# A change to a kernel

A Trainium2 kernel in raw Bass. Each change is traced through the code before it is run; then its result is given, and at the end why.

## The inputs

From the reference program:

~~~python
kernel_name = 'mk_sandwich_d1_jaxref_r8_1482c4'
_drawn_inputs = setup_inputs
def setup_inputs(seed: int=0):
    np.random.seed(seed)
    _w = jnp.asarray
    def _L0_attn_setup():
        import jax, jax.numpy as jnp
        import numpy as np
        B, N, E = (2, 256, 256)
        H, D = (16, 128)
        BASE = 10000.0
        def rope(t, offset=0):
            d = t.shape[-1]
            pos = jnp.arange(t.shape[1], dtype=jnp.float32) + offset
            inv = BASE ** (-jnp.arange(0, d, 2, dtype=jnp.float32) / d)
            ang = pos[:, None] * inv[None, :]
            cos = jnp.cos(ang)[None, :, None, :]
            sin = jnp.sin(ang)[None, :, None, :]
            t1, t2 = (t[..., :d // 2], t[..., d // 2:])
            return jnp.concatenate([t1 * cos - t2 * sin, t2 * cos + t1 * sin], axis=-1)
        key = jax.random.key(seed)
        ks = jax.random.split(key, 6)
        s = lambda k, shape, fan: jax.random.normal(k, shape, jnp.float32) / np.sqrt(fan)
        return {'x': jax.random.normal(ks[0], (B, N, E), jnp.float32), 'Wq': s(ks[1], (H * D, E), E), 'Wkv': s(ks[2], (2 * D, E), E), 'Wkvh': s(ks[3], (2 * H, E), E), 'Wg': s(ks[4], (2 * H, E), E), 'Wout': s(ks[5], (E, H * D), H * D)}
    _L0_attn_in = _L0_attn_setup()
    def _L0_ffn_setup():
        import jax, jax.numpy as jnp
        import numpy as np
        GROUP_SIZE = 64
        def ternary_quant(w_fp32, g=GROUP_SIZE):
            w = w_fp32.astype(jnp.bfloat16)
            w_g = w.reshape(-1, g)
            scale = jnp.clip(jnp.mean(jnp.abs(w_g), axis=-1, keepdims=True), 1e-08, None)
            q = jnp.clip(jnp.round(w_g / scale), -1, 1)
            w_hat = (q * scale).reshape(w.shape)
            return w + jax.lax.stop_gradient(w_hat - w)
        def rms_norm(x):
            eps = jnp.finfo(x.dtype).eps.astype(jnp.float32)
            xf = x.astype(jnp.float32)
            inv = jax.lax.rsqrt(jnp.mean(xf * xf, axis=-1, keepdims=True) + eps)
            return (xf * inv).astype(x.dtype)
        key = jax.random.key(seed)
        k1, k2, k3 = jax.random.split(key, 3)
        B, S, D = (2, 256, 256)
        H = 4 * D
        x = jax.random.normal(k1, (B, S, D), dtype=jnp.float32).astype(jnp.bfloat16)
        w_gate_up = jax.random.normal(k2, (2 * H, D), dtype=jnp.float32) * 0.02
        w_proj = jax.random.normal(k3, (D, H), dtype=jnp.float32) * 0.02
        return {'x': x, 'w_gate_up': w_gate_up, 'w_proj': w_proj}
    _L0_ffn_in = _L0_ffn_setup()
    _d = {'L0_attn_x': _L0_attn_in['x'], 'L0_attn_Wq': _L0_attn_in['Wq'], 'L0_attn_Wkv': _L0_attn_in['Wkv'], 'L0_attn_Wkvh': _L0_attn_in['Wkvh'], 'L0_attn_Wg': _L0_attn_in['Wg'], 'L0_attn_Wout': _L0_attn_in['Wout'], 'L0_ffn_w_gate_up': _L0_ffn_in['w_gate_up'], 'L0_ffn_w_proj': _L0_ffn_in['w_proj']}
    _x0 = _d['L0_attn_x']
    _d['L0_attn_x'] = jax.random.normal(jax.random.fold_in(jax.random.key(seed), 1), (16, 256, 256), dtype=_x0.dtype)
    del _x0
    return _d
def setup_inputs(seed=0):
    import zlib
    import numpy as np
    out = dict(_drawn_inputs(seed))
    spreads = {}
    factors = {}
    for name, (base, spread) in spreads.items():
        noise = np.random.default_rng([zlib.crc32(name.encode()), seed]).standard_normal(out[name].shape)
        drawn = base * np.exp(spread * noise) if base else spread * noise
        out[name] = jnp.asarray(drawn.astype(out[name].dtype))
    for name, factor in factors.items():
        out[name] = (out[name] * factor).astype(out[name].dtype)
    return out
~~~

## The kernel

This version passes the check below. Parts that the changes do not touch are left out, as marked.

~~~python
from contextlib import ExitStack
import numpy as np
import concourse.bass as bass
from concourse import mybir
F32 = mybir.dt.float32
F32R = mybir.dt.float32r
BF16 = mybir.dt.bfloat16
ACT = mybir.ActivationFunctionType
ALU = mybir.AluOpType
AX = mybir.AxisListType
P = 128
BATCH, N, E = 16, 256, 256
H, D = 16, 128
FF = 4 * E
GROUP = 64
LN_EPS = 1e-5
RMS_EPS = float(np.finfo(np.float32).eps)
ROPE_BASE = 10000.0
NT = N // P
ET = E // P
TILES = BATCH * NT
HP = 2
PAIRS = H // HP
STEPS = BATCH * PAIRS
FT = FF // P
MASKED = -1e30
ARENA = 15360
LAG = dict(project=0, cos=0, swap=0, key=0, rope=1, score=1, softmax=2, turn=3, value=4, out=5)
# ... lines 29 to 35 stand in the diff
             store=6, values=6, values_hi=7, values_lo=7, vh_late=7)
TAIL = dict(copy=5, stats=7, invert=9, norm_a=11, norm_b=12, add=14)
TAIL_LAST = dict(copy=5, stats=6, invert=6, norm_a=7, norm_b=7, add=7)
FLAG = dict(stats=0, norm=1, turn=1, up=2, sum=3, down=3, z=3, out=4)
FDRAIN = FLAG["out"]
FLEAD = 8
UNIT0 = dict(stats=-4, invert=-3, norm_a=-2, norm_b=-1, turn=0, split=0, split_lo=1, up=PAIRS + 1, multiply=PAIRS + 2)
FSTART = PAIRS + 1
FC = 2
WSTEP = dict(cast=5, sum=6, scale=7, above=9, below=10, decide=14, sign=16, change=17, finish=18, turn=23, copy=23,
             store_chunk=23, next_load=13)
CHUNKS = 6
ROUND = 2 * PAIRS
ROWS_STEP = 1
KH_LEAD = 2
PLACE_DVE = {PAIRS - 6: 0, PAIRS - 4: 1, PAIRS - 2: 2, PAIRS: 3}
PLACE_POOL = {PAIRS: 4, PAIRS + 1: 5}
def sandwich_kernel(nc, x, wq, wkv, wkvh, wg, wout, wgu, wproj, rope, out):
    ctx = ExitStack()
    with ctx:
        def sb(name, shape, dt=F32):
            return ctx.enter_context(nc.sbuf_tensor(name, shape, dt))
        def sem(name):
            return ctx.enter_context(nc.semaphore(name))
        X = sb("X", [P, TILES, E])
        wq_hi = sb("wq_hi", [P, ET, H, D], F32R)
        wq_lo = sb("wq_lo", [P, ET, H, D], F32R)
        wkv_hi = sb("wkv_hi", [P, ET, 2 * D], F32R)
        wkv_lo = sb("wkv_lo", [P, ET, 2 * D], F32R)
# ... lines 65 to 69 left out
        ident = sb("ident", [P, P])
# ... lines 71 to 75 left out
        moved = sb("moved", [P, NT * E])
# ... lines 77 to 79 left out
        vals_hi = [sb(f"vals_hi{i}", [P, NT, D], F32R) for i in range(2)]
        vals_lo = [sb(f"vals_lo{i}", [P, NT, D], F32R) for i in range(2)]
# ... lines 82 to 114 left out
        v_flat = carve(N)
        coef = carve(N)
# ... lines 117 to 179 left out
        x2_minus, x2_bias = small3[:, 40:42], small3[:, 42:44]
        z_minus, z_bias = small3[:, 44:46], small3[:, 46:48]
        minus_one = small3[:, 48:50]
        rows_dram = nc.dram_tensor("w_rows", [CHUNKS + 1, P, FF], F32, kind="Internal").ap()
        tern_dram = nc.dram_tensor("w_tern_t", [CHUNKS, P, FF // 2], F32, kind="Internal").ap()
        kh_dram = nc.dram_tensor("kh_rows", [BATCH, H, N], F32, kind="Internal").ap()
        psum = ctx.enter_context(nc.psum_tensor("psum", [P, 8, 512], F32))
        bank = [psum[:, i, :] for i in range(8)]
        Q_BANK, O_BANK, Y_BANK, F_BANK = bank[0], bank[5], bank[6], bank[7]
        S_BANK, PT_BANK = bank[1:3], bank[3:5]
        Z_BANK = [bank[4], bank[6]]
        heads = lambda ap, n: ap.rearrange("p (h n) -> p h n", n=n)
        by_rows = lambda rows, t: rows.rearrange("p t e -> p (t e)").rearrange("p (b k t c) -> p t k b c", b=4, k=ET, t=NT)[:, t]
        by_blocks = lambda x_tile: x_tile.rearrange("p (k b c) -> p k b c", k=ET, b=4)
        moved_in = moved[:, :].rearrange("p (a g c) -> p g a c", a=4, c=P // 4)
        turned_out = F_BANK.rearrange("p (g q a) -> p g a q", a=4, q=P // 4)
        consts = sem("consts")
        zeroed = sem("zeroed")
        tables_in = sem("tables_in")
        x_first, x_second, x_half, x_rest = (sem(f"x_{k}") for k in ("first", "second", "half", "rest"))
        w_in = {k: sem(f"w_in_{k}") for k in ("q0", "q1", "kv", "hg", "o")}
        w_turned, w_hi_done, w_lo_done = sem("w_turned"), sem("w_hi_done"), sem("w_lo_done")
        ln1_stats, ln1_aggr, ln1_eps, ln1_inv, ln1_biased, ln1_done = (
            sem(f"ln1_{k}") for k in ("stats", "aggr", "eps", "inv", "biased", "done"))
        xt_turned, xt_hi_done, xt_lo_done = sem("xt_turned"), sem("xt_hi_done"), sem("xt_lo_done")
        x_moved = sem("x_moved")
        kg_ready, k_swapped, k_cos_done, k_sin_done, k_ready = (
            sem(k) for k in ("kg_ready", "k_swapped", "k_cos_done", "k_sin_done", "k_ready"))
        gate_exp, gate_one, decay_done, coef_done, kvw_done, cum_done = (
# ... lines 209 to 215 stand in the diff
        ln2_done, x1_done = sem("ln2_done"), sem("x1_done")
        ln1_neg, ln2_neg = sem("ln1_neg"), sem("ln2_neg")
        last_lo_done = sem("last_lo_done")
        q_ready, q_swapped, q_cosined, q_sined, q_roped = (
            sem(k) for k in ("q_ready", "q_swapped", "q_cosined", "q_sined", "q_roped"))
        kh_in = [sem(f"kh_in{i}") for i in range(4)]
        k_scaled = sem("k_scaled")
        s_ready, s_max, p_exp, p_inv, p_ready = (
            sem(k) for k in ("s_ready", "s_max", "p_exp", "p_inv", "p_ready"))
        pt_ready, pt_hi_done, pt_lo_done, o_ready, o_hi_done, o_lo_done, y_added = (
            sem(k) for k in ("pt_ready", "pt_hi_done", "pt_lo_done", "o_ready", "o_hi_done", "o_lo_done", "y_added"))
        wt_rows, wt_in, wt_stored, wt_back = (sem(f"wt_{k}") for k in ("rows", "in", "stored", "back"))
        wt_cast, wt_summed, wt_scaled, wt_above, wt_compared, wt_decided, wt_signed, wt_changed, wt_done, wt_turned, wt_copied = (
            sem(f"wt_{k}") for k in ("cast", "summed", "scaled", "above", "compared", "decided", "signed", "changed", "done",
                                     "turned", "copied"))
        wgu_placed, wpr_placed = sem("wgu_placed"), sem("wpr_placed")
        x2_moved = sem("x2_moved")
        x2_stats, x2_aggr, x2_eps, x2_neg, x2_inv, x2_biased, x2_norm, x2_turned, x2_hi_done, x2_lo_done = (
            sem(f"x2_{k}") for k in ("stats", "aggr", "eps", "neg", "inv", "biased", "norm", "turned", "hi_done",
                                     "lo_done"))
        gate_ready, up_ready, gate_silu, h_ready, h_squared, ht_hi_done, ht_lo_done = (
            sem(k) for k in ("gate_ready", "up_ready", "gate_silu", "h_ready", "h_squared", "ht_hi_done", "ht_lo_done"))
        h_added, h_summed, sum_ready, z_floored, z_ready = (
            sem(k) for k in ("h_added", "h_summed", "sum_ready", "z_floored", "z_ready"))
        z_stats, z_aggr, z_eps, z_neg, z_inv, z_biased, z_norm, res_done = (
            sem(k) for k in ("z_stats", "z_aggr", "z_eps", "z_neg", "z_inv", "z_biased", "z_norm", "res_done"))
        tile_done = sem("tile_done")
        stored = [sem(f"stored{i}") for i in range(2)]
        block = ctx.enter_context(nc.Block())
        def at_least(eng, s, value):
            if not (isinstance(value, int) and value <= 0):
                eng.wait_ge(s, value)
# ... lines 248 to 252 left out
        def front_at(g0, s, stage):
            if g0 == 0 and FIRST.get(stage) == s:
                return PAIRS
            if g0 + 2 * PAIRS < STEPS and AHEAD.get(stage) == s:
                return g0 + 2 * PAIRS
            if 0 < g0 and g0 + PAIRS < STEPS and FRONT.get(stage) == s:
                return g0 + PAIRS
# ... lines 260 to 273 left out
        def chunks_done(c0, of=1):
# ... lines 275 to 311 left out
        FIRST_BANK = S_BANK[1]
# ... lines 313 to 334 left out
        def _(sp):
# ... lines 336 to 358 left out
                g = g0 + p
                if isinstance(g, int) and not g < STEPS:
                    return
                row = kh_flat[bass.ds(address(g * (H * N // PAIRS)), HP * N)]
                at_least(sp, k_scaled, g - 3)
                if p % PAIRS == 0:
                    sp.wait_ge(kh_stored, g * (16 // PAIRS) + 16)
                elif is_first(g, -1):
                    sp.wait_ge(kh_stored, 16)
                sp.dma_start(kh_all[p % 4], row.rearrange("(h n) -> h n", n=N).partition_broadcast(P))\
                  .then_inc(kh_in[p % 4], 16)
            def spread_blocks(rows, landed):
                flat = rows.rearrange("p t e -> p (t e)")
                for b in range(4):
                    sp.dma_start(moved[b * 32:(b + 1) * 32, :].rearrange("q (a g) -> q a g", a=4),
                                 flat[:, b * P:(b + 1) * P]).then_inc(landed, 16)
            def batch(g0, par, steps):
                for s in range(steps):
                    if isinstance(g0, int) and g0 == STEPS - PAIRS and s == 0:
                        sp.wait_ge(wt_in, 16 + 16 * CHUNKS)
                        sp.wait_ge(wt_stored, 16 + 16 * CHUNKS)
                        for c in range(CHUNKS):
                            sp.dma_start(w_final[c], tern_dram[c]).then_inc(wt_back, 16)
                    c0 = front_at(g0, s, "store")
                    if c0 is not None:
                        store_kh(c0, 1 - par)
                    if not is_first(g0, s) and not is_first(g0, s - 1):
                        spread_kh(g0, s + KH_LEAD)
                    c0 = front_at(g0, s, "move")
# ... lines 388 to 394 stand in the diff
                        if c < CHUNKS - ET:
                            o = o.rearrange("p (t e) -> p t e", e=E)
                        sp.dma_start(o, i_).then_inc(wt_rows, 16)
                    if isinstance(g0, int) and g0 == 0 and s == PAIRS - 1:
                        sp.wait_ge(w_turned, len(turns))
                        sp.dma_start(w_stage.rearrange("p (t e) -> p t e", e=E), gu_rows[0]).then_inc(wt_in, 16)
                        sp.dma_start(X[:, half:TILES, :], tile_rows[:, half:TILES, :]).then_inc(x_rest, 16)
                    c0 = chunk_at(g0, s, "next_load")
                    if c0 is not None:
                        rows = rows_flat[bass.ds(address(c0 * (P * FF // ROUND) + P * FF // 2), P * FF)]
                        sp.wait_ge(wt_rows, 16 * CHUNKS)
                        sp.dma_start(w_stage, rows.rearrange("(p f) -> p f", f=FF)).then_inc(wt_in, 16)
                    c0 = chunk_at(g0, s, "store_chunk")
                    if c0 is not None:
                        rows = tern_flat[bass.ds(address(c0 * (P * FF // 2 // ROUND) - P * FF // 4), P * FF // 2)]
                        sp.wait_ge(wt_copied, chunks_done(c0) + ROUND)
                        sp.dma_start(rows.rearrange("(p f) -> p f", f=FF // 2), w_turned_bf).then_inc(wt_stored, 16)
            store_kh(0, 0)
            for p in range(1, KH_LEAD + 2):
                spread_kh(0, p)
            sp.dma_start(X[:, 2 * NT:half, :], tile_rows[:, 2 * NT:half, :]).then_inc(x_half, 16)
            over_batches(sp, batch)
            out_rows = out.rearrange("b (t p) e -> p (b t) e", p=P)
            def move_x2(u):
                sp.wait_ge(x2_norm, u * NT + NT)
                sp.wait_ge(x2_turned, u)
                spread_blocks(x2_rows(u, u % 2), x2_moved)
            for u in range(1, 4):
                move_x2(u)
# ... lines 424 to 436 left out
        def _(pool):
            nc.gpsimd.memset(minus_half[:, :], -0.5).then_inc(zeroed, 1)
            nc.gpsimd.memset(ident[:, :], 0.0).then_inc(zeroed, 1)
# ... lines 440 to 444 left out
            for m in (ident, ident_bf):
# ... lines 446 to 593 left out
            def batch(g0, par, steps):
                for s in range(steps):
# ... lines 596 to 607 left out
                    c0 = front_at(g0, s, "invert")
# ... lines 609 to 613 left out
                    c0 = front_at(g0, s, "key_sin")
                    if c0 is not None:
                        key_sin(c0)
                    c0 = front_at(g0, s, "key_rope")
# ... lines 618 to 636 left out
        def _(pe):
            def three_passes(o, pairs_hi_lo, start=True, stop=True, skip=False):
                passes = [ab for ah, al, bh, bl in pairs_hi_lo for ab in ((ah, bh), (ah, bl), (al, bh))]
                for i, (a, b) in enumerate(passes):
                    last = nc.tensor.matmul(o, a, b, start=start and i == 0, stop=stop and i == len(passes) - 1,
                                            skip_group_check=skip)
                return last
            def keep_busy(b, count):
                for _ in range(count):
                    nc.tensor.transpose(b[:, 0:P], ident[:, :], ident[:, :])
            def turn_weight(i):
# ... lines 648 to 662 left out
                else:
                    blocks = [(b[:, (j * ET + t) * P:(j * ET + t + 1) * P],
                               stage_o[:, t, (what[1] + j) * D:(what[1] + j + 1) * D])
                              for j in range(2) for t in range(ET)]
                for o, i_ in blocks:
                    n = i_.shape[0]
                    last = nc.tensor.transpose(o, i_, ident[0:n, 0:n])
                last.then_inc(w_turned, 1)
            def turn_x(c0, par):
                at_least(pe, vh_copied, c0)
                if c0 == 0:
                    for t in range(NT):
                        pe.wait_ge(ln1_done, (t + 1) * (PAIRS // NT))
                        for k in range(ET):
                            last = nc.tensor.transpose(FIRST_BANK[:, k * N + t * P:k * N + (t + 1) * P],
                                                       xn[:, t, k * P:(k + 1) * P], ident[:, :])
                    last.then_inc(xt_turned, PAIRS)
                    return
                pe.wait_ge(ln1_done, c0 + PAIRS)
                for k in range(ET):
                    for t in range(NT):
                        last = nc.tensor.transpose(F_BANK[:, k * N + t * P:k * N + (t + 1) * P],
                                                   xn[:, t, k * P:(k + 1) * P], ident[:, :])
                last.then_inc(xt_turned, PAIRS)
            def project_keys(c0, par):
                pe.wait_ge(xt_lo_done, c0 + PAIRS)
                xs = [(xt_hi[par][:, k, :], xt_lo[par][:, k, :]) for k in range(ET)]
                three_passes(F_BANK[:, 0:N], [(wkv_hi[:, k, 0:D], wkv_lo[:, k, 0:D], *xs[k]) for k in range(ET)])
                three_passes(F_BANK[:, N:2 * N], [(whg_hi[:, k, :], whg_lo[:, k, :], *xs[k]) for k in range(ET)])\
                    .then_inc(kg_ready, PAIRS)
            def first_keys():
                halves = ((F_BANK[:, 0:N], wkv_hi, wkv_lo, slice(0, D)), (F_BANK[:, N:2 * N], whg_hi, whg_lo, slice(0, P)))
                pe.wait_ge(w_lo_done, 2)
                pe.wait_ge(xt_hi_done, PAIRS)
                for i, (o, hi, lo, c) in enumerate(halves):
                    for k in range(ET):
                        nc.tensor.matmul(o, hi[:, k, c], xt_hi[0][:, k, :], start=i == 0 and k == 0, stop=False,
                                         skip_group_check=True)
                        nc.tensor.matmul(o, lo[:, k, c], xt_hi[0][:, k, :], start=False, stop=False, skip_group_check=True)
                pe.wait_ge(xt_lo_done, PAIRS)
                for o, hi, _, c in halves:
                    for k in range(ET):
                        last = nc.tensor.matmul(o, hi[:, k, c], xt_lo[0][:, k, :], start=False, stop=k == ET - 1,
                                                skip_group_check=True)
                last.then_inc(kg_ready, PAIRS)
            def project_values(c0, par):
                if c0 > 0:
                    pe.wait_ge(cum_done, c0 + PAIRS)
                b = F_BANK if c0 else FIRST_BANK
                for t in range(NT):
                    last = three_passes(b[:, t * D:(t + 1) * D], [
                        (xt_hi[par][:, k, t * P:(t + 1) * P], xt_lo[par][:, k, t * P:(t + 1) * P],
                         wkv_hi[:, k, D:2 * D], wkv_lo[:, k, D:2 * D]) for k in range(ET)])
                last.then_inc(v_ready, PAIRS)
            def make_values(c0, par):
                pe.wait_ge(cum_done, c0 + PAIRS)
                three_passes(F_BANK[:, 0:N], [(wkv_hi[:, k, D:2 * D], wkv_lo[:, k, D:2 * D], xt_hi[par][:, k, :],
                                               xt_lo[par][:, k, :]) for k in range(ET)]).then_inc(v_made, PAIRS)
            def turn_values(c0, par):
                pe.wait_ge(v_taken, c0 - PAIRS)
                for t in range(NT):
# ... lines 724 to 732 stand in the diff
                for t in range(NT):
                    last = nc.tensor.transpose(F_BANK[:, t * 2 * H:(t + 1) * 2 * H], kv_cum[par][0:2 * H, t * P:(t + 1) * P],
                                               ident[0:2 * H, 0:2 * H])
                last.then_inc(vh_turned, PAIRS)
            def spread_first():
                pe.wait_ge(cum_done, PAIRS)
                for j in range(HP):
                    last = nc.tensor.matmul(S_BANK[0][:, j * N:(j + 1) * N], ident[0:2 * H, j:j + 1].to_broadcast([2 * H, P]),
                                            kv_cum[0][0:2 * H, :], start=True, stop=True, skip_group_check=True)
                last.then_inc(kh_spread, 1)
            def project(g0, par, s):
                at = pair_at(g0, s, LAG["project"])
                if at:
                    g, p, _ = at
                    if p == 0:
                        pe.wait_ge(xt_lo_done, g0 + PAIRS)
                    if g0 == 0:
                        pe.wait_ge(w_lo_done, 3 + p)
                    at_least(pe, q_swapped, g)
                    for j in range(HP):
                        h = p * HP + j
                        last = three_passes(Q_BANK[:, j * N:(j + 1) * N],
                                            [(wq_hi[:, k, h, :], wq_lo[:, k, h, :], xt_hi[par][:, k, :],
                                              xt_lo[par][:, k, :]) for k in range(ET)])
                    last.then_inc(q_ready, 1)
            def score(g0, par, s):
                at = pair_at(g0, s, LAG["score"])
                if at:
                    g, p, _ = at
# ... lines 762 to 773 left out
            def turn(g0, par, s):
                at = pair_at(g0, s, LAG["turn"])
                if at:
# ... lines 777 to 781 left out
                    for j in range(HP):
                        b = PT_BANK[j]
                        at_least(pe, pt_lo_done, head_count(g - 1, j))
                        nc.tensor.transpose(b[:, 0:P], tb[:, j, 2 * P:3 * P], ident[:, :])
                        nc.tensor.transpose(b[:, P:2 * P], tb[:, j, 0:P], ident[:, :])
                        nc.tensor.transpose(b[:, 2 * P:3 * P], tb[:, j, P:2 * P], ident[:, :]).then_inc(pt_ready, 1)
            def value(g0, par, s):
                at = pair_at(g0, s, LAG["value"])
                if at:
                    g, p, back = at
                    vh, vl, ph, pl = vals_hi[par ^ back], vals_lo[par ^ back], pt_hi[p % 2], pt_lo[p % 2]
# ... lines 793 to 799 left out
                    three_passes(O_BANK, [(vh[:, 0, :], vl[:, 0, :], ph[:, first], pl[:, first])], stop=False, skip=True)
                    three_passes(heads(O_BANK, N)[:, :, P:N], [(vh[:, 1, :], vl[:, 1, :], ph[:, second], pl[:, second])],
                                 start=False, skip=True).then_inc(o_ready, 1)
            def project_out(g0, par, s):
                at = pair_at(g0, s, LAG["out"])
                if at:
# ... lines 806 to 811 left out
                    for j in range(HP):
                        h = p * HP + j
                        for t in range(NT):
                            ts = slice(t * P, (t + 1) * P)
                            last = three_passes(Y_BANK[:, t * E:(t + 1) * E],
# ... lines 817 to 819 left out
                    last.then_inc(y_added, 1)
            def weights_turn(g0, s):
                c0 = chunk_at(g0, s, "turn")
                if c0 is not None:
                    b = F_BANK.bitcast(BF16)
                    pe.wait_ge(wt_done, chunks_done(c0))
                    pe.wait_ge(vh_copied, g0 + ROUND)
                    for a in range(FF // P):
                        last = nc.tensor.transpose(b[:, a * P:(a + 1) * P], w_tern[:, a * P:(a + 1) * P], ident_bf[:, :])
                    last.then_inc(wt_turned, ROUND)
            def up(u, i, c):
# ... lines 831 to 840 left out
                for half, gone in enumerate((gate_silu, h_ready)):
                    at_least(pe, gone, u * (FT // FC) + (c - 1))
                    for j in range(FC):
                        col = half * FF + (c * FC + j) * P
                        parts = [(k, part[i]) for k in range(ET) for part in (x2_hi, x2_lo)]
                        for n, (k, part) in enumerate(parts):
                            last = nc.tensor.matmul(bank[c % 2 * 2 + half][:, j * N:(j + 1) * N], wgu_t[:, k, col:col + P],
                                                    part[:, k, :], start=n == 0 and j == 0, stop=n == len(parts) - 1,
                                                    skip_group_check=True)
                    last.then_inc((gate_ready, up_ready)[half], 1)
            def turn_x2(u, i):
# ... lines 852 to 855 left out
                for k in range(ET):
                    for t in range(NT):
                        last = nc.tensor.transpose(F_BANK[:, k * N + t * P:k * N + (t + 1) * P],
                                                   x2_rows(u, i)[:, t, k * P:(k + 1) * P], ident[:, :])
                last.then_inc(x2_turned, 1)
            def sum_tiles(u, i):
                pe.wait_ge(h_summed, u + 1)
                at_least(pe, z_floored, u)
                for t in range(NT):
                    last = nc.tensor.matmul(O_BANK[:, t:t + 1], squares[i][:, 0, t * P:(t + 1) * P], ones[:, :],
                                            start=t == 0, stop=True, skip_group_check=True)
                last.then_inc(sum_ready, 1)
            def down(u, i):
                for c in range(FT // FC):
# ... lines 870 to 877 left out
                    for t in range(NT):
                        parts = [(f, part[i]) for f in range(c * FC, (c + 1) * FC) for part in (ht_hi, ht_lo)]
                        for n, (f, part) in enumerate(parts):
                            last = nc.tensor.matmul(Z_BANK[i][:, t * E:(t + 1) * E], part[:, f, t * P:(t + 1) * P],
                                                    wpr_t[:, f, :], start=c == 0 and t == 0 and n == 0, stop=f == FT - 1,
                                                    skip_group_check=True)
                last.then_inc(z_ready, 1)
            def step(u0, s):
# ... lines 886 to 898 left out
                at = unit_at(u0, s, FLAG["sum"])
# ... lines 900 to 904 left out
            def batch(g0, par, steps):
                for s in range(steps):
# ... lines 907 to 918 left out
                    c0 = front_at(g0, s, "vh_late")
                    if c0 is not None:
                        turn_vh(c0, 1 - par)
                    c0 = front_at(g0, s, "keys")
# ... lines 923 to 935 left out
                    c0 = front_at(g0, s, "turn")
                    if c0 == PAIRS:
                        turn_x(c0, 1 - par)
                    c0 = front_at(g0, s, "values")
                    if c0 is not None:
                        project_values(c0, 1 - par)
                    c0 = front_at(g0, s, "made")
                    if c0 is not None:
                        make_values(c0, 1 - par)
                    c0 = front_at(g0, s, "turned")
# ... lines 946 to 954 left out
            keep_busy(F_BANK, 9)
            turn_weight(0)
            keep_busy(F_BANK, 2)
            turn_weight(1)
            keep_busy(F_BANK, 3)
# ... lines 960 to 965 left out
        def _(act):
            def weight_hi(i):
# ... lines 968 to 970 left out
                nc.scalar.activation(o, view(bank[b]), ACT.Copy).then_inc(w_hi_done, 1)
# ... lines 972 to 977 left out
                    nc.scalar.activation(o, i_, ACT.Identity, bias=ln1_bias[:, t:t + 1],
                                         scale=ln1_rstd[:, t:t + 1]).then_inc(ln1_done, PAIRS // NT)
            def norm_y(c0, tiles):
                act.wait_ge(ln2_biased, c0 + PAIRS)
                act.wait_ge(x1_done, c0 + PAIRS)
                for t in tiles:
                    nc.scalar.activation(y_norm[:, t, :], y_sb[:, t, :], ACT.Identity, bias=ln2_bias[:, t:t + 1],
                                         scale=ln2_rstd[:, t:t + 1]).then_inc(ln2_done, PAIRS // NT)
            def split_x(c0, par):
                act.wait_ge(xt_turned, c0 + PAIRS)
                at_least(act, q_ready, c0 - PAIRS)
                nc.scalar.activation(xt_hi[par][:, :, :].rearrange("p k n -> p (k n)"), F_BANK if c0 else FIRST_BANK, ACT.Copy)\
                    .then_inc(xt_hi_done, PAIRS)
            def swap_keys(c0):
                act.wait_ge(gate_one, c0 + PAIRS)
                at_least(act, k_ready, c0)
                nc.scalar.activation(k_swap[0:D // 2, :], F_BANK[D // 2:D, 0:N], ACT.Copy).then_inc(k_swapped, PAIRS // 2)
                nc.scalar.activation(k_swap[D // 2:D, :], F_BANK[0:D // 2, 0:N], ACT.Copy).then_inc(k_swapped, PAIRS // 2)
            def gates(c0):
                act.wait_ge(kg_ready, c0 + PAIRS)
                nc.scalar.activation(F_BANK[2 * H:4 * H, N:2 * N], F_BANK[2 * H:4 * H, N:2 * N], ACT.Exp, scale=-1.0)\
                    .then_inc(gate_exp, PAIRS)
            def values_hi(c0, par):
                act.wait_ge(v_ready, c0 + PAIRS)
                at_least(act, o_ready, c0 - PAIRS)
                nc.scalar.activation(vals_hi[par][:, :, :].rearrange("p t d -> p (t d)"),
                                     (F_BANK if c0 else FIRST_BANK)[:, 0:N], ACT.Copy)\
                    .then_inc(v_hi_done, PAIRS)
# ... lines 1006 to 1012 stand in the diff
                nc.scalar.activation(y_sb.rearrange("p t e -> p (t e)"), Y_BANK, ACT.Copy).then_inc(y_copied, PAIRS)
            def swap(g0, s):
                at = pair_at(g0, s, LAG["swap"])
                if at:
                    g, p, _ = at
                    half = D // 2
                    act.wait_ge(q_cosined, g + 1)
                    at_least(act, q_roped, g - 1)
                    flat = q_swap[p % 2].rearrange("p h n -> p (h n)")
                    nc.scalar.activation(flat[0:half, :], Q_BANK[half:D, :], ACT.Copy)
                    nc.scalar.activation(flat[half:D, :], Q_BANK[0:half, :], ACT.Copy).then_inc(q_swapped, 1)
            def exponent(g0, s):
                at = pair_at(g0, s, LAG["softmax"])
                if at:
                    g, p, _ = at
                    tb = T[p % 2]
                    at_least(act, p_inv, g - 3)
                    for j in range(HP):
                        act.wait_ge(s_max, head_count(g, j))
                        nc.scalar.activation(tb[:, j, 0:2 * P], tb[:, j, 0:2 * P], ACT.Exp, scale=-1.0,
                                             bias=nmax[p % 4][:, 2 * j:2 * j + 1], accum_out=rsum[p % 4][:, 2 * j:2 * j + 1])
                        nc.scalar.activation(tb[:, j, 2 * P:3 * P], tb[:, j, 2 * P:3 * P], ACT.Exp, scale=-1.0,
                                             bias=nmax[p % 4][:, 2 * j + 1:2 * j + 2],
                                             accum_out=rsum[p % 4][:, 2 * j + 1:2 * j + 2]).then_inc(p_exp, 1)
            def split_pt(g0, par, s):
                at = pair_at(g0, s, LAG["turn"])
                if at:
                    g, p, back = at
                    vh = vh_col[par ^ back]
# ... lines 1042 to 1044 left out
                    for j in range(HP):
                        h, b = H + p * HP + j, PT_BANK[j]
                        act.wait_ge(pt_ready, head_count(g, j))
                        nc.scalar.activation(pt_hi[p % 2][:, j * N:(j + 1) * N], b[:, 0:N], ACT.Copy, scale=vh[:, 0, h:h + 1])
                        nc.scalar.activation(pt_hi[p % 2][:, HP * N + j * P:HP * N + (j + 1) * P], b[:, N:N + P], ACT.Copy,
                                             scale=vh[:, 1, h:h + 1]).then_inc(pt_hi_done, 1)
            def split_o(g0, s):
                at = pair_at(g0, s, LAG["value"])
                if at:
# ... lines 1054 to 1056 left out
                    nc.scalar.activation(o_hi[p % 2].rearrange("p h n -> p (h n)"), O_BANK, ACT.Copy).then_inc(o_hi_done, 1)
            def weights_cast(g0, s):
                c0 = chunk_at(g0, s, "cast")
                if c0 is not None:
                    act.wait_ge(wt_in, chunks_done(c0))
                    at_least(act, wt_done, chunks_done(c0) - ROUND)
                    nc.scalar.activation(w_bf, w_stage, ACT.Copy).then_inc(wt_cast, ROUND)
            def weights_copy(g0, s):
                c0 = chunk_at(g0, s, "copy")
                if c0 is not None:
                    act.wait_ge(wt_turned, chunks_done(c0))
                    nc.scalar.activation(w_turned_bf.bitcast(BF16), F_BANK.bitcast(BF16), ACT.Copy).then_inc(wt_copied, ROUND)
# ... lines 1069 to 1075 left out
            def high_hidden(u, i, c):
# ... lines 1077 to 1079 left out
                nc.scalar.activation(ht_hi[i][:, tiles, :], hid[i][:, tiles, :], ACT.Copy).then_inc(ht_hi_done, 1)
# ... lines 1081 to 1102 left out
            def split_x2(u, i):
# ... lines 1104 to 1107 left out
                nc.scalar.activation(x2_hi[i][:, :, :].rearrange("p k n -> p (k n)"), F_BANK, ACT.Copy)\
# ... lines 1109 to 1139 left out
            def batch(g0, par, steps):
                for s in range(steps):
                    exponent(g0, s)
                    first_silu(g0, s)
                    c0 = front_at(g0, s, "gates")
# ... lines 1145 to 1149 left out
                    c0 = front_at(g0, s, "values_hi")
                    if c0 is not None:
                        values_hi(c0, 1 - par)
# ... lines 1153 to 1161 left out
                    c0 = front_at(g0, s, "split")
                    if c0 is not None:
                        split_x(c0, 1 - par)
                    c0 = front_at(g0, s, "key_swap")
                    if c0 is not None:
                        swap_keys(c0)
                    for t, stage in enumerate(("norm_a", "norm_b")):
# ... lines 1169 to 1171 left out
                        c0 = front_at(g0, s, stage)
                        if c0 is not None:
                            norm_x(c0, (t,))
                    c0 = front_at(g0, s, "taken")
# ... lines 1176 to 1186 left out
                    if is_first(g0, s):
                        weight_hi(3)
                        values_hi(0, 0)
# ... lines 1190 to 1203 left out
        def _(dve):
# ... lines 1205 to 1234 left out
            def split_x(c0, par):
                dve.wait_ge(xt_hi_done, c0 + PAIRS)
                nc.vector.tensor_tensor(xt_lo[par][:, :, :].rearrange("p k n -> p (k n)"), F_BANK if c0 else FIRST_BANK,
# ... lines 1238 to 1240 left out
            def keys_cos(c0):
# ... lines 1242 to 1244 left out
                nc.vector.tensor_tensor(k_cos, F_BANK[:, 0:N], cosk, ALU.mult).then_inc(k_cos_done, PAIRS)
            def gates_one(c0):
                dve.wait_ge(gate_exp, c0 + PAIRS)
                at_least(dve, decay_done, c0)
                nc.vector.tensor_scalar(gate_e[rows, :], F_BANK[2 * H:4 * H, N:2 * N], 1.0, None, ALU.add)\
                    .then_inc(gate_one, PAIRS)
            def decay_rows(c0):
                return F_BANK[2 * H:4 * H, N:2 * N] if c0 else S_BANK[0][2 * H:4 * H, 0:N]
            def decays(c0, half):
                tokens = slice(half * P, (half + 1) * P)
                dve.wait_ge(gate_one, c0 + PAIRS)
                if half == 0:
                    if c0 == 0:
                        dve.wait_ge(w_lo_done, 2)
                    else:
                        dve.wait_ge(k_swapped, c0 + PAIRS)
                nc.vector.reciprocal(decay_rows(c0)[:, tokens], gate_e[rows, tokens]).then_inc(decay_done, PAIRS // 2)
            def coefs(c0):
                dve.wait_ge(decay_done, c0 + PAIRS)
                nc.vector.tensor_tensor_scan(coef[rows, :], ones[2 * H:4 * H, :].to_broadcast([2 * H, N]),
                                             decay_rows(c0), 1.0, ALU.mult, ALU.mult).then_inc(coef_done, PAIRS)
            def weigh_kv(c0):
                dve.wait_ge(coef_done, c0 + PAIRS)
                dve.wait_ge(k_swapped, c0 + PAIRS)
                nc.vector.tensor_tensor(F_BANK[rows, N + 1:2 * N], F_BANK[rows, N + 1:2 * N], coef[rows, 0:N - 1], ALU.mult)\
                    .then_inc(kvw_done, PAIRS)
            def sum_kv(c0, par):
                dve.wait_ge(kvw_done, c0 + PAIRS)
                at_least(dve, kh_stored, c0 * (16 // PAIRS) - 16)
# ... lines 1274 to 1279 stand in the diff
                                        vals_hi[par][:, :, :].rearrange("p t d -> p (t d)").bitcast(F32), ALU.subtract)\
                    .then_inc(v_lo_done, PAIRS)
            def copy_vh(c0, par):
                dve.wait_ge(vh_turned, c0 + PAIRS)
                dve.wait_ge(v_hi_done, c0 + PAIRS)
                at_least(dve, pt_hi_done, (c0 - PAIRS) * HP)
                first = N if c0 > PAIRS else 0
                nc.vector.tensor_copy(vh_col[par][:, :, :].rearrange("p t h -> p (t h)"), F_BANK[:, first:first + NT * 2 * H])\
                    .then_inc(vh_copied, PAIRS)
            def stats_y(c0):
                dve.wait_ge(y_copied, c0 + PAIRS)
                for t in range(NT):
                    nc.vector.bn_stats(ln2_stat[:, t, :], y_sb[:, t, :]).then_inc(ln2_stats, PAIRS // NT)
            def gather_y(c0):
                dve.wait_ge(ln2_stats, c0 + PAIRS)
                for t in range(NT):
                    nc.vector.bn_aggr(ln2_agg[:, t, :], ln2_stat[:, t, :]).then_inc(ln2_aggr, PAIRS // NT)
            def scale_first():
                dve.wait_ge(kh_spread, 1)
                dve.wait_ge(k_ready, PAIRS)
                nc.vector.tensor_tensor(k_head[0], keys[0].unsqueeze(1).to_broadcast([P, HP, N]), heads(S_BANK[0], N), ALU.mult)\
                    .then_inc(k_scaled, 1)
            def queries_cos(g0, s):
                at = pair_at(g0, s, LAG["cos"])
                if at:
                    g, p, _ = at
                    dve.wait_ge(q_ready, g + 1)
                    at_least(dve, q_roped, g - 1)
# ... lines 1308 to 1330 left out
            def split_pt(g0, par, s, j):
                at = pair_at(g0, s, LAG["turn"])
                if at:
                    g, p, back = at
                    vh, h, b = vh_col[par ^ back], H + p * HP + j, PT_BANK[j]
                    dve.wait_ge(pt_hi_done, head_count(g, j))
                    at_least(dve, o_ready, g - 1)
                    for t, (o, i) in enumerate(((slice(j * N, (j + 1) * N), slice(0, N)),
                                                (slice(HP * N + j * P, HP * N + (j + 1) * P), slice(N, N + P)))):
                        last = nc.vector.scalar_tensor_tensor(pt_lo[p % 2][:, o], b[:, i], vh[:, t, h:h + 1],
                                                              pt_hi[p % 2][:, o].bitcast(F32), ALU.mult, ALU.subtract)
                    last.then_inc(pt_lo_done, 1)
# ... lines 1343 to 1350 left out
            def weights_sum(g0, s):
                c0 = chunk_at(g0, s, "sum")
# ... lines 1353 to 1453 left out
            def split_x2(u, i):
                dve.wait_ge(x2_hi_done, u + 1)
                nc.vector.tensor_tensor(x2_lo[i][:, :, :].rearrange("p k n -> p (k n)"), F_BANK,
                                        x2_hi[i][:, :, :].rearrange("p k n -> p (k n)").bitcast(F32), ALU.subtract)\
                    .then_inc(x2_lo_done, 1)
            def step(u0, s):
# ... lines 1460 to 1466 left out
                at = unit_at(u0, s, FLAG["sum"])
# ... lines 1468 to 1478 left out
                        fold_squares(*at)
                at = unit_at(u0, s, FLAG["stats"])
                if at and at[0] > 0:
                    stats_x2(at[0])
                at = unit_at(u0, s, FLAG["turn"])
                if at and at[0] > 0:
                    turn_x2(at[0])
                at = unit_at(u0, s, FLAG["up"])
                if at:
                    multiply(*at, 2)
                at = unit_at(u0, s, FLAG["turn"])
                if at and at[0] > 0:
                    split_x2(*at)
                at = unit_at(u0, s, FLAG["z"])
                if at:
                    sum_floor(*at)
                at = unit_at(u0, s, FLAG["up"])
                if at:
                    add_squares(*at, 1)
                    multiply(*at, 3)
                    if last_unit(at[0]):
                        split_last(*at, 3)
                    add_squares(*at, 2)
            def batch(g0, par, steps):
                if isinstance(g0, int) and g0 == 0:
                    dve.wait_ge(x_second, 16)
                for s in range(steps):
                    weights_sum(g0, s)
                    weights_below(g0, s)
# ... lines 1508 to 1513 stand in the diff
                    c0 = front_at(g0, s, "split_lo")
                    if c0 is not None:
                        split_x(c0, 1 - par)
                    if first_unit_at(g0, s, "split_lo"):
                        split_x2(0, 0)
                    c0 = front_at(g0, s, "key_cos")
                    if c0 is not None:
                        keys_cos(c0)
                    for half, stage in enumerate(("decay_a", "decay_b")):
                        c0 = front_at(g0, s, stage)
                        if c0 is not None:
                            decays(c0, half)
                    c0 = front_at(g0, s, "coef")
                    if c0 is not None:
                        coefs(c0)
                    c0 = tail_at(g0, s, "stats")
                    if c0 is not None:
                        stats_y(c0)
                        gather_y(c0)
                    if is_first(g0, s - 2) or is_first(g0, s - 3):
                        queries_cos(g0, s)
                    invert_sums(g0, s)
                    c0 = front_at(g0, s, "gates_one")
                    if c0 is not None:
                        gates_one(c0)
                    for t, stage in enumerate(("stats_a", "stats_b")):
                        c0 = front_at(g0, s, stage)
                        if c0 is not None:
                            stats_x(c0, (t,))
                            if t == NT - 1:
                                gather_x(c0)
                    c0 = front_at(g0, s, "weigh")
                    if c0 is not None:
                        weigh_kv(c0)
                    c0 = front_at(g0, s, "sum")
                    if c0 is not None:
                        sum_kv(c0, 1 - par)
                    c0 = front_at(g0, s, "values_lo")
                    if c0 is not None:
                        values_lo(c0, 1 - par)
                    c0 = front_at(g0, s, "vh")
# ... lines 1555 to 1572 left out
                    c0 = front_at(g0, s, "vh_late")
                    if c0 is not None:
                        copy_vh(c0, 1 - par)
                    if is_first(g0, s):
                        values_lo(0, 0)
# ... lines 1578 to 1608 left out
def rope_tables():
    d = np.arange(0, D, 2, dtype=np.float32)
    inv = (ROPE_BASE ** (-d.astype(np.float64) / D)).astype(np.float32)
# ... lines 1612 to 1614 left out
    return np.stack([c, s, c / np.sqrt(D), s / np.sqrt(D)], axis=1).astype(np.float32)
# ... lines 1616 to 1627 left out
~~~

## The check

Each version is built for the chip and then run in the instruction-level simulator with its race detector on. The run must end, and the outputs must be finite and agree with the reference within bounds. A version can fail by a data race, a semaphore race, a deadlock, NaN or inf, wrong values, a read of memory that it has not written, or a refusal by the build. The simulator fills memory that was never written with NaN and refuses most reads of bytes that still belong to an earlier tile.

## Change 1, to the kernel above

~~~diff
--- before.py
+++ after.py
@@ -29,7 +29,7 @@
 DRAIN = LAG["out"] + 3
 VH_STEP = 1
 FRONT = dict(move=-1, turn=0, split=0, split_lo=1, keys=1, gates=2, gates_one=2, key_swap=2, key_cos=3, key_sin=3, key_rope=4,
-             decay_a=3, decay_b=4, coef=5, weigh=5, sum=5, store=6, made=5, taken=5, turned=6, values_hi=7, values_lo=7, vh=7)
+             decay_a=3, decay_b=4, coef=5, weigh=5, sum=5, store=6, made=5, taken=5, move_values=6, turned=6, fill_values=7, values_hi=7, values_lo=7, vh=7)
 AHEAD = dict(stats_a=3, stats_b=4, invert=5, norm_a=6, norm_b=6, move=7)
 FIRST = dict(stats_a=0, stats_b=0, invert=0, norm_a=1, norm_b=1, turn=2, split=2, split_lo=3, keys=3, gates=4,
              gates_one=4, key_swap=4, key_cos=5, key_sin=6, key_rope=6, decay_a=5, decay_b=6, coef=6, weigh=6, sum=6,
@@ -209,7 +209,7 @@
             sem(k) for k in ("gate_exp", "gate_one", "decay_done", "coef_done", "kvw_done", "cum_done"))
         v_ready, v_hi_done, v_lo_done, vh_turned, vh_copied = (
             sem(k) for k in ("v_ready", "v_hi_done", "v_lo_done", "vh_turned", "vh_copied"))
-        v_made, v_taken = sem("v_made"), sem("v_taken")
+        v_made, v_taken, v_moved = sem("v_made"), sem("v_taken"), sem("v_moved")
         kh_stored, kh_spread = sem("kh_stored"), sem("kh_spread")
         y_copied, ln2_stats, ln2_aggr, ln2_eps, ln2_inv, ln2_biased = (
             sem(k) for k in ("y_copied", "ln2_stats", "ln2_aggr", "ln2_eps", "ln2_inv", "ln2_biased"))
@@ -388,7 +388,15 @@
                     if c0 is not None:
                         sp.wait_ge(ln1_done, c0 + PAIRS)
                         at_least(sp, xt_turned, c0)
+                        at_least(sp, v_ready, c0 - PAIRS)
                         spread_blocks(xn, x_moved)
+                    c0 = front_at(g0, s, "move_values")
+                    if c0 is not None:
+                        sp.wait_ge(v_taken, c0 - PAIRS)
+                        at_least(sp, v_ready, c0)
+                        for b in range(4):
+                            sp.dma_start(moved[b * 32:(b + 1) * 32, 0:N].rearrange("q (a g) -> q a g", a=4),
+                                         v_flat[:, b * NT * 32:(b + 1) * NT * 32]).then_inc(v_moved, 16)
                     if isinstance(g0, int) and g0 == 0 and s >= ROWS_STEP and s < ROWS_STEP + CHUNKS:
                         c = min(1 + s - ROWS_STEP, CHUNKS - 1)
                         o, i_ = rows_dram[1 + s - ROWS_STEP], pr_rows[c - (CHUNKS - ET)] if c >= CHUNKS - ET else gu_rows[c]
@@ -724,9 +732,6 @@
                     last = nc.tensor.transpose(F_BANK[:, N + t * 2 * H:N + (t + 1) * 2 * H],
                                                kv_cum[par][0:2 * H, t * P:(t + 1) * P], ident[0:2 * H, 0:2 * H])
                 last.then_inc(vh_turned, PAIRS)
-                for t in range(NT):
-                    last = nc.tensor.transpose(F_BANK[:, t * D:(t + 1) * D], v_flat[:, t * P:(t + 1) * P], ident[:, :])
-                last.then_inc(v_ready, PAIRS)
             def turn_vh(c0, par):
                 pe.wait_ge(cum_done, c0 + PAIRS)
                 pe.wait_ge(v_lo_done, c0 + PAIRS)
@@ -1006,7 +1011,9 @@
             def take_values(c0):
                 act.wait_ge(v_made, c0 - PAIRS)
                 at_least(act, v_ready, c0)
-                nc.scalar.activation(v_flat, F_BANK[:, 0:N], ACT.Copy).then_inc(v_taken, PAIRS)
+                nc.scalar.activation(v_flat.rearrange("p (b t c) -> p t b c", b=4, t=NT),
+                                     F_BANK[:, 0:N].rearrange("p (t b c) -> p t b c", t=NT, b=4), ACT.Copy)\
+                    .then_inc(v_taken, PAIRS)
             def copy_y(c0):
                 act.wait_ge(y_added, c0 + PAIRS)
                 act.wait_ge(ln2_done, c0 + PAIRS)
@@ -1274,6 +1281,11 @@
                 nc.vector.tensor_tensor_scan(kv_cum[par][rows, :], ones[rows, :].to_broadcast([2 * H, N]), F_BANK[rows, N:2 * N],
                                              0.0, ALU.mult, ALU.add)\
                     .then_inc(cum_done, PAIRS)
+            def fill_values(c0):
+                dve.wait_ge(v_moved, (c0 // PAIRS - 1) * 64)
+                dve.wait_ge(vh_turned, c0 + PAIRS)
+                nc.vector.transpose(F_BANK[:, 0:N].rearrange("p (t q a) -> p t a q", t=NT, a=4),
+                                    moved[:, 0:N].rearrange("p (a t c) -> p t a c", a=4, t=NT)).then_inc(v_ready, PAIRS)
             def values_lo(c0, par):
                 dve.wait_ge(v_hi_done, c0 + PAIRS)
                 nc.vector.tensor_tensor(vals_lo[par][:, :, :].rearrange("p t d -> p (t d)"), (F_BANK if c0 else FIRST_BANK)[:, 0:N],
@@ -1508,6 +1520,9 @@
                     weights_decide(g0, s)
                     weights_sign(g0, s)
                     weights_finish(g0, s)
+                    c0 = front_at(g0, s, "fill_values")
+                    if c0 is not None and c0 > PAIRS:
+                        fill_values(c0)
                     c0 = front_at(g0, s, "turn")
                     if c0 is not None and c0 > PAIRS:
                         turn_x(c0)
~~~

### Trace

1. The diff, in order.
 - Stage table: `FRONT` gains `move_values=6` and `fill_values=7`.
 - Semaphores: `v_moved` is added.
 - SP, `move` stage: `at_least(sp, v_ready, c0 - PAIRS)` comes before `spread_blocks(xn, x_moved)`, which writes all 512 columns of `moved`.
 - SP, new stage: four DMAs from `v_flat` into `moved[:, 0:256]`, each raising `v_moved` by 16.
 - PE, `turn_values`: the two transposes of `v_flat` into `F_BANK[:, 0:N]` and their `v_ready` increment go.
 - ACT, `take_values`: `v_flat` is written in (b t c) column order.
 - DVE: `fill_values` transposes `moved[:, 0:256]` into `F_BANK[:, 0:256]` and raises `v_ready` by PAIRS. It is called first among the front stages shown in the step.

2. Stage arithmetic. `PAIRS` is 8 and `STEPS` is 128. `FRONT` gives c0 = g0 + 8 for 0 < g0, and `AHEAD` gives c0 = g0 + 16, with `move=7`. In batch g0 = 8, `move_values` runs at s = 6 with c0 = 16, `fill_values` at s = 7 with c0 = 16, and `move` at s = 7 with c0 = 24. `FRONT`'s `move=-1` is never met inside `range(steps)`.

3. Do the new counts meet? `project_values` at c0 = 0 and c0 = 8 raises `v_ready` to 16. For c0 = 16 `make_values` brings `v_made` to 8, and `take_values` waits for 8 and for `v_ready` 16, both reachable. `v_taken` becomes 8. `move_values` waits for `v_taken` 8 and `v_ready` 16, then adds 64. `fill_values` waits for (16 // 8 - 1) * 64 = 64 and lifts `v_ready` to 24. For c0 = 64 the values are 56, 64 and 448. For the last, c0 = 120, they are 112, 120 and 896. The counts agree with no drift. Whether `c0 // PAIRS` is accepted when c0 is a loop value rests on `over_batches` and the expression type, which are left out.

4. Is `v_moved` ambiguous? Four DMAs share it, but the wait is for all 64. The next round's four start only after `v_ready` reaches the new c0, which the previous fill supplies after its own wait. No partial increments of another round can fill the count, so the full-count rule is kept.

5. Does the layout give the right values? `v_flat` column b*64 + t*32 + c holds token t*128 + b*32 + c. The DMA destination is [32, 4, 64] against a source [128, 64], so partition b*32 + q, column a*64 + t*32 + c receives feature 4q + a. The Trainium skill says a VectorE transpose works on 32x32 blocks. Each (t, a) block swaps q and c, placing the value at partition b*32 + c, column t*128 + 4q + a. That is token by feature, as `values_hi` expects. Both DVE operands are fp32, the output is PSUM with 4-byte elements, and one input comes from SBUF. The operands are legal and the numbers right if the bytes in `moved` are the values.

6. Who writes the new reads? `v_flat` is written by ACT before `v_taken`, and SP waits for that. The next ACT write of `v_flat` waits `v_ready >= c0`, hence the earlier fill, which itself follows the DMAs' completion. `v_flat` is ordered both ways.

7. Is `F_BANK` kept apart? `fill_values` waits `vh_turned`, raised by the last PE transpose left in `turn_values`, and that PE work follows `v_taken`. ACT reads the bank only after `v_ready`, in `values_hi`. The next PE users `turn_x` and `weights_turn` wait for `vh_copied`, which comes after the fill on DVE and after `v_hi_done`. `values_lo` and `copy_vh` follow on DVE, and `values_lo` waits for `v_hi_done`. This closes for the printed users.

8. Can the s = 6 write of `moved` meet DVE's earlier read for `turn_x`? `turn_x(16)` reads `moved` at s = 0 of g0 = 8 and feeds the chain of `split_x`, the keys, `cum_done`, `make_values`, `v_made`, `take_values` and `v_taken`. `sp.wait_ge(v_taken, c0 - PAIRS)` is at the end of that chain. The overwrite is ordered, and the earlier x DMAs have landed too, provided the hidden `turn_x` body waits on `x_moved`.

9. Can the s = 7 `move` meet the values still in `moved`? SP at g0 = 8, s = 7, c0 = 24 waits for these:
 - `ln1_done >= 32`, from the norms at s = 6 on ACT;
 - `xt_turned >= 24`, from `turn_x(16)` at s = 0;
 - `v_ready >= c0 - PAIRS = 16`.

 By step 3, `v_ready` is already 16 before this batch's fill, and even `move_values` at s = 6 needed 16. The fill that reads `moved` raises it from 16 to 24. So the new guard admits SP before `fill_values(16)`. The same slip holds mid-way: at g0 = 56, c0 = 72 the wait is for 64, while the fill of c0 = 64 raises 64 to 72.

10. Does some other wait close it? `ln1_done` comes from `norm_x`, fed by the s = 3 and s = 4 statistics and the s = 5 inversion, none of which depend on `v_moved`. Between the stages SP may run `spread_kh`, which at s = 7 has g = 17 and waits `k_scaled >= 14`. That count concerns scaling of the current batch's earlier pairs, not the s = 7 fill. The `kh_stored` wait concerns row stores. No printed SP wait before this `move` names `v_moved`, nor any count that only this fill or later work supplies.

11. The accesses left unordered. The four value DMAs write `moved[:, 0:256]`, and the four x DMAs write the same columns without a wait for the first ones to complete. The Trainium skill states that two DMAs through the same engine and queue are not ordered in their writes, only the completion semaphore orders them. Separately, DVE reads `moved[:, 0:256]` in `fill_values` while the x DMAs may write it, since DVE's completion is awaited by nobody on SP. Both are real overlaps in bytes.

12. Remaining users. `move_x2` also writes `moved`, but for u of 1 and up it runs after `over_batches`. A unit-0 path is left out. No deadlock appears: SP at s = 6 needs ACT's s = 5 work, DVE at s = 7 needs SP's s = 6 and PE's s = 6, all earlier in their queues.

13. Weighing. Layout, counts and bank use stand up. The guard on `move` is one batch short, so from the first batch with a fill, g0 = 8, the x spread is unordered against both the value DMAs and the DVE read. This missing edge exists on every schedule, so a race detector should report it before any wrong value is compared. The lesser possibility is a build refusal over the floor division. The forecast is a data race on `moved`.

Verdict before the run: it fails with a data race (chance of passing: 5 in 100).

### Result

The version failed with a data race.

~~~text
RaceCondition: Single-core race (core 0)
WRITE(moved) without proper synchronization with prior op READ(moved) which is DVE instruction #298, but this WRITE is only synchronized with DVE instructions through #283. The current op is SDMA packets on HWDGE queue of SP (qSPDynamicHW) engines 0,1,2,3,4,5,6,7,8,9,10,11,12,13,14,15 (#46 on engine 0).
Prior Instruction I-16461 : DVE StreamTranspose out=[dt.float32@psum_set+3584:[[4096, 128], [128, 2], [1, 4], [4, 32]]] in=[dt.float32@moved_set:[[512, 128], [32, 2], [64, 4], [1, 32]]]  update:S[v_ready]+=8
Current Instruction I-127 :  SP DMACopy wait:S[v_ready]>=16 out=[dt.float32@moved_set:[[512, 32], [128, 4], [1, 128]]] in=[dt.float32@arena_set+8704:[[15360, 128], [1, 1], [1, 128]]] queue=qSPDynamicHW mode=Copy oob_is_err=True cce_op=AluOpType.bypass single_packet=False ant_dge_precooked=False  update:S[x_moved]+=16
~~~

## Trying a fix

Steps 9 and 11 found this fault: the reported DVE StreamTranspose reading `moved` is `fill_values(16)`, which raises `v_ready` from 16 to 24, while SP's overwriting x copy waits only for `v_ready>=16`. The guard must count that fill, hence wait for `c0`.

~~~diff
--- before.py
+++ after.py
@@ -389,5 +389,5 @@
                         sp.wait_ge(ln1_done, c0 + PAIRS)
                         at_least(sp, xt_turned, c0)
-                        at_least(sp, v_ready, c0 - PAIRS)
+                        at_least(sp, v_ready, c0)
                         spread_blocks(xn, x_moved)
                     c0 = front_at(g0, s, "move_values")
~~~

At `g0` = 8 the move of `c0` = 24 now waits for 24, so the fill has read `moved` and, through its own `v_moved` wait, the value copies have landed. At `g0` = 0 the wait is 16, which `project_values` supplies from s = 6. The new risk is a deadlock, but `fill_values` needs only SP's and PE's s = 6 work. A fault in left-out lines or later batches remains possible, though less likely than a pass. Chance of passing: 86 in 100.

The patched version passed the check.

The run confirms the forecast: the raised guard passes, and no second fault shows; the patched version was not run on a chip. The patch cures the fault. It gives up the overlap of the x spread with the value copies and the fill, which was the race itself, and it holds back SP's later instructions until that fill is done, because SP's queue is in order. The forecast's "needs only SP's and PE's s = 6 work" is too narrow: DVE's own earlier calls, such as `weights_sum(g0, s)`, stand before `fill_values` in its queue. No other printed place needs mending.

## Why change 1 failed

An overwrite of a shared buffer by another engine has to be ordered after its last reader, by the count that this reader raises or by one raised once it is done; a count that earlier producers already supply does not do that. The rule comes from the message and the code. Before the change, the printed writers of `moved` were the spreads of x and x2, and the existing `at_least(sp, xt_turned, c0)` most likely followed the earlier read for x.

A chip would be exposed as well (not run): the Trainium skill's architecture page calls unsynced concurrent access to the same memory a real hazard.

The trace in hindsight. The forecast of the trace was right, and step 9 decided it.

Two details are false. Step 7 names "The next PE users `turn_x`", but PE's printed batch calls it under `if c0 == PAIRS`, and the fill runs only for c0 > PAIRS; there DVE's own `turn_x` is called. Step 11's "awaited by nobody on SP" is too wide: the next batch's `move_values` at c0 = 24 waits for `v_ready` 24, which is too late for this `move`.

The message settles the doubt over `c0 // PAIRS`: the build went through. The other overlap in step 11, value DMAs against x DMAs, was not reported by the run. It is likely real, and the patched version closes it too, because the fill waits for the value DMAs through `v_moved`. Step 8 rested on the left-out `turn_x` body.

To carry over. When a change gives an existing staging buffer a second reader, check that some wait orders the next overwrite after that read. If the wait is on the reader's own semaphore, work out with real numbers that its count includes that reader's increment and is not one that earlier producers already supply.
